# Setup of the CIN kernel reordered: Y computed by pair groups, with W0 and W1 loaded in pieces and the Z assembly rescheduled to match

A Trainium2 kernel in raw Bass, reviewed for correctness before it was run.

## The reference

~~~python
import numpy as np
import jax
import jax.numpy as jnp
def _softmax(x, axis=-1):
    return jax.nn.softmax(x, axis=axis)
def _gelu(x):
    return jax.nn.gelu(x, approximate=True)
def _silu(x):
    return jax.nn.silu(x)
def _sigmoid(x):
    return jax.nn.sigmoid(x)
def _layernorm(x, axis=-1, eps=1e-05):
    m = jnp.mean(x, axis=axis, keepdims=True)
    v = jnp.var(x, axis=axis, keepdims=True)
    return (x - m) / jnp.sqrt(v + eps)
def _scatter_add(tgt, idx, src, axis=0):
    return tgt.at[idx].add(src)
def _segment_sum(src, seg, n):
    return jax.ops.segment_sum(src, seg, n)
kernel_name = 'mk_rec_standalone_d1_rec_r8_6adf0b'
def setup_inputs(seed: int=0):
    np.random.seed(seed)
    _w = jnp.asarray
    def _rec_inputs():
        import jax
        import jax.numpy as jnp
        _rk = jax.random.key(seed)
        r_x = -0.000611745 + 1.00059 * jax.random.normal(jax.random.fold_in(_rk, 1), (512, 39, 64), jnp.float32)
        return r_x
    r_x = _rec_inputs()
    def _L0_rec_setup():
        import jax, jax.numpy as jnp
        import numpy as np
        B, M, D = (1024, 39, 64)
        H1, H2 = (128, 128)
        def _cin_forward(x, Ws):
            x0 = x
            h = x
            outs = []
            for W in Ws:
                h = jnp.einsum('bid,bjd,ijh->bhd', x0, h, W)
                outs.append(h)
            out = jnp.concatenate(outs, axis=1)
            return out.sum(axis=-1)
        key = jax.random.key(seed)
        kx, k0, k1 = jax.random.split(key, 3)
        x = jax.random.normal(kx, (B, M, D), dtype=jnp.float32)
        W0 = jax.random.uniform(k0, (M, M, H1), minval=-0.05, maxval=0.05, dtype=jnp.float32)
        W1 = jax.random.uniform(k1, (M, H1, H2), minval=-0.05, maxval=0.05, dtype=jnp.float32)
        return {'x': x, 'W0': W0, 'W1': W1}
    _L0_rec_all = _L0_rec_setup()
    _L0_rec_in = {k: v for k, v in _L0_rec_all.items() if k in ('W0', 'W1')}
    del _L0_rec_all
    return {'r_x': r_x, 'L0_rec_W0': _L0_rec_in['W0'], 'L0_rec_W1': _L0_rec_in['W1']}
def reference(r_x, L0_rec_W0, L0_rec_W1):
    import jax
    import jax.numpy as jnp
    def _L0_rec_ref(x, W0, W1):
        import jax, jax.numpy as jnp
        import numpy as np
        B, M, D = (1024, 39, 64)
        H1, H2 = (128, 128)
        def _cin_forward(x, Ws):
            x0 = x
            h = x
            outs = []
            for W in Ws:
                h = jnp.einsum('bid,bjd,ijh->bhd', x0, h, W)
                outs.append(h)
            out = jnp.concatenate(outs, axis=1)
            return out.sum(axis=-1)
        return _cin_forward(x, (W0, W1))
    y = _L0_rec_ref(r_x, L0_rec_W0, L0_rec_W1)
    return y
_drawn_inputs = setup_inputs
def setup_inputs(seed=0):
    import zlib
    import numpy as np
    out = dict(_drawn_inputs(seed))
    spreads = {}
    factors = {}
    for name, (base, spread) in spreads.items():
        noise = np.random.default_rng([zlib.crc32(name.encode()), seed]).standard_normal(out[name].shape)
        drawn = base * np.exp(spread * noise) if base else spread * noise
        out[name] = jnp.asarray(drawn.astype(out[name].dtype))
    for name, factor in factors.items():
        out[name] = (out[name] * factor).astype(out[name].dtype)
    return out
~~~

## The kernel before

This version passed the check below.

~~~python
from contextlib import ExitStack
from itertools import product as every
import concourse.bass as bass
from concourse import mybir
F32 = mybir.dt.float32
ALU = mybir.AluOpType
FIELDS = 39
BLOCKS = {"P": (0, 7), "Q": (7, 7), "S": (14, 7), "p": (21, 6), "q": (27, 6), "s": (33, 6), "A": (0, 20), "B": (21, 18)}
LONE = 20
WINDOWS = ["PQB", "QBS", "BSP", "pqA", "qAs", "Asp"]
WIDE = 32
LISTED = 115
SINGLES = 10
PAIRED = LISTED - SINGLES
def block(name):
    first, n = BLOCKS[name]
    return list(range(first, first + n))
def window(w):
    return [f for name in WINDOWS[w] for f in block(name)]
ROW_W = [f for name in "pqAsp" + "PQBSP" for f in block(name)]
ROW_D = [f for name in "PQS" for f in block(name) + block(name)[:3]] + [f for name in "pqs" for f in block(name) + block(name)[:2]]
D_B = len(ROW_D)
ROW_D += block("B")
D_SINGLES = len(ROW_D)
ROW_D += block("p")[3:] + block("P") + block("Q") + block("p")[:3] + block("s")[3:] + block("S") + block("q") + block("s")[:4]
WINDOW_AT = [44, 51, 58, 0, 6, 12]
D_AT = {"P": 0, "Q": 10, "S": 20, "p": 30, "q": 38, "s": 46}
D_LONE = 26
TRIANGLES = [(0, 10, 0, "P"), (1, 10, 1, "Q"), (2, 10, 2, "S"), (0, 49, 3, "p"), (3, 10, 4, "q"), (3, 58, 5, "s")]
RECTANGLES = [
    (1, 38, 1, "P", 0, 7, "Q", 0, 7), (1, 87, 1, "Q", 0, 4, "S", 0, 7), (2, 87, 2, "Q", 4, 7, "S", 0, 7),
    (2, 38, 2, "S", 0, 7, "P", 0, 7), (0, 70, 3, "s", 0, 6, "p", 0, 6), (0, 106, 3, "p", 0, 3, "q", 0, 3),
    (3, 31, 4, "p", 3, 6, "q", 0, 6), (3, 49, 4, "p", 0, 3, "q", 3, 6), (3, 79, 5, "q", 0, 6, "s", 0, 6)]
LONE_LISTS = [(0, 38, 0, 0, 11), (2, 108, 2, 11, 18)]
PARTS = [[(0, 0, 49), (3, 49, 115)], [(1, 0, 115)], [(2, 0, 115)], [(4, 0, 58), (5, 58, 115)]]
def run_slot(n, m):
    if 2 * m <= n:
        return m * n
    return (n - m) * n + m
def w0_pairs():
    pairs = [(a, b) for a in block("P") + block("Q") + block("S") for b in block("B")]
    for x, y in ("PQ", "QS", "SP", "pq", "qs", "sp"):
        pairs += [(f, g) for f in block(x) for g in block(y)]
    for x in "PQSpqs":
        n = len(block(x))
        pairs += [(block(x)[j], block(x)[j + m]) for m in range(n) for j in range(n - m)]
    return pairs
W0_PAIRS = w0_pairs()
Y_WIDTH = len(W0_PAIRS)
Y_COLUMN = {frozenset(pair): c for c, pair in enumerate(W0_PAIRS)}
assert Y_WIDTH == FIELDS * (FIELDS + 1) // 2
def affine(at, counts):
    zero = (0,) * len(counts)
    start = at(*zero)
    steps = [at(*(zero[:k] + (1,) + zero[k + 1:])) - start if n > 1 else 0 for k, n in enumerate(counts)]
    for index in every(*(range(n) for n in counts)):
        assert at(*index) == start + sum(s * i for s, i in zip(steps, index))
    return start, list(zip(steps, counts))
def cin_kernel(nc: bass.Bass, x_w: bass.AP, x_d: bass.AP, w0: bass.AP, w1: bass.AP, c1: bass.AP, out: bass.AP):
    P, ALL_PAIRS, W_WORDS = x_w.shape
    D_WORDS = x_d.shape[2]
    HID = w1.shape[2]
    PAIRS = 64
    UNIT = 8
    FOUR = 4
    BATCHES = ALL_PAIRS // PAIRS
    UNITS = ALL_PAIRS // UNIT
    FOURS = ALL_PAIRS // FOUR
    B = 2 * PAIRS
    BANK = 512
    PROD = 4 * LISTED
    PRODS, WS, DS = 2, 2, 2
    IN_BATCH = PAIRS // UNIT
    EACH = PAIRED // IN_BATCH
    HALVES = [(0, EACH // 2), (EACH // 2, EACH)]
    REST = LISTED - IN_BATCH * EACH
    REST_HALVES = [(0, EACH // 2), (EACH // 2, REST)]
    WORDS = 56832
    assert B == P == HID == 128 and W_WORDS == len(ROW_W) and D_WORDS == len(ROW_D)
    ctx = ExitStack()
    with ctx:
        def sem(name):
            return ctx.enter_context(nc.semaphore(name))
        arena = ctx.enter_context(nc.sbuf_tensor("arena", [P, WORDS], F32))
        used = [0]
        def take(words):
            at = used[0]
            used[0] += words
            assert used[0] <= WORDS
            return at
        def view(start, *dims, rows=(0, P)):
            ap = [[WORDS, rows[1] - rows[0]]] + [[step, count] for step, count in dims]
            return bass.AP(arena, rows[0] * WORDS + start, ap)
        c0 = take(PAIRED * HID)
        s0 = [take(LISTED * B)]
        prod0 = take(PRODS * UNIT * PROD)
        w_0 = take(WS * UNIT * W_WORDS)
        d_0 = take(DS * UNIT * D_WORDS)
        t_0 = take(EACH * B)
        out_sb0 = take(2 * HID)
        ident0 = take(HID)
        c1_0 = take(SINGLES * HID)
        s0.append(take(LISTED * B))
        y0 = c0
        w1_0 = y0 + FIELDS * Y_WIDTH
        assert prod0 <= w1_0 and w1_0 + FIELDS * HID <= w_0
        z0 = s0[1]
        w0_0, w0_second0 = d_0, w_0
        c1_second0 = d_0 + Y_WIDTH
        assert REST <= EACH and w0_second0 + Y_WIDTH <= d_0 and c1_second0 + SINGLES * HID <= out_sb0
        banks = [ctx.enter_context(nc.psum_tensor(f"stage{i}", [P, BANK], F32)) for i in range(6)]
        out_ps = ctx.enter_context(nc.psum_tensor("out_ps", [P, BANK], F32))
        RING = len(banks)
        z_zeroed = sem("z_zeroed")
        ident_zeroed = sem("ident_zeroed")
        ident_ready = sem("ident_ready")
        w0_loaded = sem("w0_loaded")
        w0_ready = sem("w0_ready")
        w1_loaded = [sem(f"w1_loaded{i}") for i in range(3)]
        c1_loaded = sem("c1_loaded")
        c1_ready = sem("c1_ready")
        z_copied = sem("z_copied")
        z_begun = sem("z_begun")
        z_ready = sem("z_ready")
        filled = sem("filled")
        emptied = sem("emptied")
        w_loaded = [sem(f"w_loaded{i}") for i in range(WS)]
        d_loaded = [sem(f"d_loaded{i}") for i in range(DS)]
        prod_ready = sem("prod_ready")
        singles_ready = sem("singles_ready")
        staged = sem("staged")
        weighed = sem("weighed")
        out_free = sem("out_free")
        out_stored = sem("out_stored")
        W1_PIECES = [(0, 6), (6, 18), (18, FIELDS)]
        Y_PARTS = [(0, Y_WIDTH // 2), (Y_WIDTH // 2, Y_WIDTH)]
        Y_BANKS = FIELDS * len(Y_PARTS)
        Y_BANKS_OF = {x: (block(x)[-1] + 1) * len(Y_PARTS) for x in "PQSpqs"}
        TURNS = [(k, min(FOUR, PAIRED - k)) for k in range(0, PAIRED, FOUR)]
        SETUP_BANKS = Y_BANKS + len(TURNS)
        def filled_through_unit(u):
            return SETUP_BANKS + UNIT // FOUR * (u + 1)
        def emptied_through_four(q):
            return SETUP_BANKS + 2 * (q + 1)
        def y_at(f, a, b):
            return y0 + f * Y_WIDTH + Y_COLUMN[frozenset((a, b))]
        def z_at(column, w, slot, i):
            return z0 + (slot - SINGLES) * B + WIDE * column + window(w).index(i)
        def triangle_runs():
            for column, slot, w, x in TRIANGLES:
                fields = block(x)
                for m in range(len(fields)):
                    for part in WINDOWS[w]:
                        yield column, slot + run_slot(len(fields), m), w, x, fields, m, part
        NOT_MET = {("QS", 1, "Q"), ("QS", 2, "P"), ("SP", 2, "S"), ("sp", 3, "q"), ("pq", 3, "p"), ("pq", 4, "s")}
        block_ = ctx.enter_context(nc.Block())
        @block_.gpsimd
        def _(pool):
            nc.gpsimd.memset(view(z0, (1, PAIRED * B)), 0.0).then_inc(z_zeroed, 1)
            ident = view(ident0, (1, HID))
            nc.gpsimd.memset(ident, 0.0).then_inc(ident_zeroed, 1)
            pool.wait_ge(ident_zeroed, 1)
            nc.gpsimd.affine_select(out=ident, in_=ident, compare_op=ALU.not_equal, fill=1.0, base=0,
                                    pattern=[[-1, HID]], channel_multiplier=1).then_inc(ident_ready, 1)
            pool.wait_ge(z_zeroed, 1)
            def own_term(counts, z, y):
                to, to_axes = affine(z, counts)
                at, axes = affine(y, counts)
                return nc.gpsimd.tensor_copy(view(to, *to_axes), view(at, *axes))
            def within_block(letter):
                for column, slot, w, x, fields, m, part in triangle_runs():
                    if part == x == letter:
                        own_term((len(fields) - m, len(fields)),
                                 lambda j, c: z_at(column, w, slot + j, fields[c]),
                                 lambda j, c: y_at(fields[c], fields[j], fields[j + m]))
            def with_second_block(letter):
                for column, slot, w, x, x0, x1, y, g0, g1 in RECTANGLES:
                    if x != letter:
                        continue
                    f, g, n = block(x)[x0:x1], block(y), g1 - g0
                    for m in range(len(g) - g0):
                        done = own_term((x1 - x0, min(g1, len(g) - m) - g0),
                                        lambda a, b: z_at(column, w, slot + a * n + b, g[g0 + b + m]),
                                        lambda a, b: y_at(f[a], g[g0 + b], g[g0 + b + m]))
                return done
            def with_lone():
                for column, slot, w, b0, b1 in LONE_LISTS:
                    for x, y in ("pp", "pq", "ps", "qq", "qs", "ss"):
                        f = [b for b in block(x) if b0 <= b - 21 < b1]
                        if not f:
                            continue
                        at, i = slot + f[0] - 21 - b0, block(y)
                        if x != y:
                            own_term((len(f), len(i)), lambda j, c: z_at(column, w, at + j, i[c]),
                                     lambda j, c: y_at(LONE, f[j], i[c]))
                            continue
                        for m in range(i[-1] - f[0] + 1):
                            own_term((min(len(f), i[-1] - f[0] + 1 - m),), lambda j: z_at(column, w, at + j, f[j] + m),
                                     lambda j: y_at(LONE, f[j], f[j] + m))
            for letter in "PQSpqs":
                pool.wait_ge(emptied, Y_BANKS_OF[letter])
                within_block(letter)
                if letter == "S":
                    with_lone()
                with_second_block(letter).then_inc(z_copied, 1)
            pool.wait_ge(filled, SETUP_BANKS)
            nc.gpsimd.memset(ident, 0.0).then_inc(out_free, 1)
        @block_.sync
        def _(sp):
            sp.dma_start(view(w0_0, (1, Y_WIDTH)), w0[0]).then_inc(w0_loaded, 16)
            sp.dma_start(view(w0_second0, (1, Y_WIDTH)), w0[1]).then_inc(w0_loaded, 16)
            for i, (f0, f1) in enumerate(W1_PIECES):
                sp.dma_start(view(w1_0 + f0 * HID, (HID, f1 - f0), (1, HID)), w1[:, f0:f1, :])\
                    .then_inc(w1_loaded[i], 16)
            sp.dma_start(view(c1_0, (1, SINGLES * HID)), c1[0]).then_inc(c1_loaded, 16)
            sp.dma_start(view(c1_second0, (1, SINGLES * HID)), c1[1]).then_inc(c1_loaded, 16)
            def load_windows(u):
                if u >= WS:
                    sp.wait_ge(filled, filled_through_unit(u - WS))
                sp.dma_start(view(w_0 + u % WS * UNIT * W_WORDS, (W_WORDS, UNIT), (1, W_WORDS)),
                             x_w[:, u * UNIT:(u + 1) * UNIT, :]).then_inc(w_loaded[u % WS], 16)
            def load_listed(u):
                if u >= DS:
                    sp.wait_ge(prod_ready, u - DS + 1)
                    sp.wait_ge(singles_ready, u - DS + 1)
                sp.dma_start(view(d_0 + u % DS * UNIT * D_WORDS, (D_WORDS, UNIT), (1, D_WORDS)),
                             x_d[:, u * UNIT:(u + 1) * UNIT, :]).then_inc(d_loaded[u % DS], 16)
            sp.wait_ge(w0_ready, 1)
            for u in range(WS):
                load_windows(u)
            sp.wait_ge(filled, Y_BANKS)
            sp.wait_ge(c1_ready, 1)
            for u in range(DS):
                load_listed(u)
            for u in range(DS, UNITS):
                load_listed(u)
                load_windows(u)
        @block_.vector
        def _(dve):
            def add(counts, z, first, second):
                to, to_axes = affine(z, counts)
                a, a_axes = affine(first, counts)
                b, b_axes = affine(second, counts)
                return nc.vector.tensor_tensor(view(to, *to_axes), view(a, *a_axes), view(b, *b_axes), ALU.add)
            def rectangles():
                for column, slot, w, x, x0, x1, y, g0, g1 in RECTANGLES:
                    for part in WINDOWS[w]:
                        if part != y and (x + y, w, part) not in NOT_MET:
                            yield column, slot, w, x + y, block(x)[x0:x1], block(y)[g0:g1], part
            def mixed_of_rectangles(pairs):
                for column, slot, w, xy, f, g, part in rectangles():
                    if xy in pairs:
                        i = block(part)
                        add((len(f), len(g), len(i)), lambda a, b, c: z_at(column, w, slot + a * len(g) + b, i[c]),
                            lambda a, b, c: y_at(f[a], g[b], i[c]), lambda a, b, c: y_at(g[b], f[a], i[c]))
            def own_of_rectangles(pairs, letters):
                for column, slot, w, xy, f, g, part in rectangles():
                    for letter in "pqs" if part == "B" else part:
                        if xy in pairs and letter in letters:
                            i = block(letter)
                            def z(a, b, c):
                                return z_at(column, w, slot + a * len(g) + b, i[c])
                            add((len(f), len(g), len(i)), z, z, lambda a, b, c: y_at(i[c], f[a], g[b]))
            def mixed_of_triangles(x0, part0):
                for column, slot, w, x, fields, m, part in triangle_runs():
                    if x == x0 and part == part0 and m:
                        i = block(part)
                        done = add((len(fields) - m, len(i)), lambda j, c: z_at(column, w, slot + j, i[c]),
                                   lambda j, c: y_at(fields[j], fields[j + m], i[c]),
                                   lambda j, c: y_at(fields[j + m], fields[j], i[c]))
                return done
            def own_of_triangles(x0, part0):
                for column, slot, w, x, fields, m, part in triangle_runs():
                    if x == x0 and part == part0:
                        i = block(part)
                        def z(j, c):
                            return z_at(column, w, slot + j, i[c])
                        add((len(fields) - m, len(i)), z,
                            z if m else lambda j, c: y_at(fields[j], fields[j], i[c]),
                            lambda j, c: y_at(i[c], fields[j], fields[j + m]))
            def own_of_sevens(letter):
                i = block(letter)
                for m in range(7):
                    slot = SINGLES + run_slot(7, m)
                    def z(x, j, c):
                        return z_at(x, x, slot + j, i[c])
                    add((3, 7 - m, len(i)), z, z if m else lambda x, j, c: y_at(7 * x + j, 7 * x + j, i[c]),
                        lambda x, j, c: y_at(i[c], 7 * x + j, 7 * x + j + m))
            def own_of_second_block(xy):
                for column, slot, w, x, x0, x1, y, g0, g1 in RECTANGLES:
                    if x + y == xy:
                        f, g, i, n = block(x)[x0:x1], block(y)[g0:g1], block(y), g1 - g0
                        def z(a, b, c):
                            return z_at(column, w, slot + a * n + b, i[c])
                        done = add((x1 - x0, n, len(i)), z, z, lambda a, b, c: y_at(i[c], f[a], g[b]))
                return done
            def own_of_lone(letter):
                i = block(letter)
                for column, slot, w, b0, b1 in LONE_LISTS:
                    def z(b, c):
                        return z_at(column, w, slot + b, i[c])
                    add((b1 - b0, len(i)), z, z, lambda b, c: y_at(i[c], 21 + b0 + b, LONE))
            def products(u):
                dve.wait_ge(d_loaded[u % DS], 16 * (u // DS + 1))
                if u >= PRODS:
                    dve.wait_ge(filled, filled_through_unit(u - PRODS))
                d, to = d_0 + u % DS * UNIT * D_WORDS, prod0 + u % PRODS * UNIT * PROD
                D, T = (D_WORDS, UNIT), (PROD, UNIT)
                mult = nc.vector.tensor_tensor
                for column, slot, w, x in TRIANGLES:
                    n, at, x_at = len(block(x)), to + column * LISTED + slot, d + D_AT[x]
                    whole = (n + 1) // 2
                    mult(view(at, T, (n, whole), (1, n)), view(x_at, D, (0, whole), (1, n)),
                         view(x_at, D, (1, whole), (1, n)), ALU.mult)
                    if n % 2 == 0:
                        mult(view(at + n * n // 2, T, (1, n // 2)), view(x_at, D, (1, n // 2)),
                             view(x_at + n // 2, D, (1, n // 2)), ALU.mult)
                for column, slot, w, b0, b1 in LONE_LISTS:
                    mult(view(to + column * LISTED + slot, T, (1, b1 - b0)), view(d + D_B + b0, D, (1, b1 - b0)),
                         view(d + D_LONE, D, (0, b1 - b0)), ALU.mult)
                for column, slot, w, x, x0, x1, y, g0, g1 in RECTANGLES:
                    done = mult(view(to + column * LISTED + slot, T, (g1 - g0, x1 - x0), (1, g1 - g0)),
                                view(d + D_AT[x] + x0, D, (1, x1 - x0), (0, g1 - g0)),
                                view(d + D_AT[y] + g0, D, (0, x1 - x0), (1, g1 - g0)), ALU.mult)
                done.then_inc(prod_ready, 1)
            dve.wait_ge(w0_loaded, 32)
            w0_all = view(w0_0, (1, Y_WIDTH))
            nc.vector.tensor_tensor(w0_all, w0_all, view(w0_second0, (1, Y_WIDTH)), ALU.add).then_inc(w0_ready, 1)
            dve.wait_ge(c1_loaded, 32)
            c1_all = view(c1_0, (1, SINGLES * HID))
            nc.vector.tensor_tensor(c1_all, c1_all, view(c1_second0, (1, SINGLES * HID)), ALU.add).then_inc(c1_ready, 1)
            dve.wait_ge(z_zeroed, 1)
            SEVENS = ("PQ", "QS", "SP")
            dve.wait_ge(emptied, Y_BANKS_OF["P"])
            mixed_of_triangles("P", "B")
            mixed_of_triangles("P", "Q").then_inc(z_begun, 1)
            dve.wait_ge(emptied, Y_BANKS_OF["Q"])
            mixed_of_rectangles(("PQ",))
            mixed_of_triangles("Q", "B")
            mixed_of_triangles("Q", "S").then_inc(z_begun, 1)
            dve.wait_ge(z_begun, 1)
            own_of_triangles("P", "Q")
            dve.wait_ge(z_copied, 1)
            own_of_second_block("PQ")
            dve.wait_ge(emptied, Y_BANKS_OF["S"])
            mixed_of_rectangles(("QS", "SP"))
            mixed_of_triangles("S", "B")
            mixed_of_triangles("S", "P").then_inc(z_begun, 1)
            dve.wait_ge(z_begun, 3)
            own_of_rectangles(("PQ",), "S")
            own_of_triangles("Q", "S")
            own_of_triangles("S", "P")
            dve.wait_ge(z_copied, 2)
            own_of_second_block("QS")
            dve.wait_ge(emptied, Y_BANKS_OF["p"])
            own_of_rectangles(SEVENS, "p")
            own_of_sevens("p")
            mixed_of_triangles("p", "q")
            mixed_of_triangles("p", "A").then_inc(z_begun, 1)
            dve.wait_ge(z_begun, 4)
            own_of_triangles("p", "A")
            dve.wait_ge(z_copied, 3)
            own_of_second_block("SP")
            own_of_lone("p")
            dve.wait_ge(emptied, Y_BANKS_OF["q"])
            own_of_rectangles(SEVENS, "q")
            own_of_sevens("q")
            own_of_triangles("p", "q")
            mixed_of_rectangles(("pq",))
            mixed_of_triangles("q", "s")
            mixed_of_triangles("q", "A").then_inc(z_begun, 1)
            dve.wait_ge(z_begun, 5)
            own_of_rectangles(("pq",), "A")
            own_of_triangles("q", "A")
            own_of_lone("q")
            dve.wait_ge(z_copied, 4)
            own_of_second_block("pq")
            dve.wait_ge(emptied, Y_BANKS_OF["s"])
            own_of_rectangles(SEVENS, "s")
            own_of_sevens("s")
            own_of_triangles("q", "s")
            own_of_lone("s")
            mixed_of_rectangles(("qs", "sp"))
            mixed_of_triangles("s", "p")
            mixed_of_triangles("s", "A").then_inc(z_begun, 1)
            dve.wait_ge(z_begun, 6)
            own_of_rectangles(("qs", "sp"), "Ap")
            own_of_triangles("s", "A")
            own_of_triangles("s", "p")
            dve.wait_ge(z_copied, 5)
            own_of_second_block("qs")
            dve.wait_ge(z_copied, 6)
            own_of_second_block("sp").then_inc(z_ready, 1)
            dve.wait_ge(z_ready, 1)
            for u in range(UNITS):
                products(u)
        @block_.scalar
        def _(act):
            def singles(u):
                act.wait_ge(d_loaded[u % DS], 16 * (u // DS + 1))
                nc.scalar.copy(view(prod0 + u % PRODS * UNIT * PROD, (PROD, UNIT), (LISTED, 4), (1, SINGLES)),
                               view(d_0 + u % DS * UNIT * D_WORDS + D_SINGLES, (D_WORDS, UNIT), (SINGLES, 4), (1, SINGLES)))\
                    .then_inc(singles_ready, 1)
            g = 0
            for f in range(FIELDS):
                for a, b in Y_PARTS:
                    act.wait_ge(filled, g + 1)
                    nc.scalar.copy(view(y0 + f * Y_WIDTH + a, (1, b - a)), banks[g % RING][:, 0:b - a]).then_inc(emptied, 1)
                    g += 1
            act.wait_ge(z_ready, 1)
            for u in range(PRODS):
                singles(u)
            for k, n in TURNS:
                act.wait_ge(filled, g + 1)
                nc.scalar.copy(view(c0 + k * HID, (1, n * HID)), banks[g % RING][:, 0:n * HID]).then_inc(emptied, 1)
                g += 1
            def take_out(n):
                act.wait_ge(weighed, IN_ALL * (n + 1) if n < BATCHES - 1 else IN_ALL * n + 1)
                if n >= 1:
                    act.wait_ge(out_stored, 16 * n)
                nc.scalar.copy(view(out_sb0, (1, 2 * HID)), out_ps[:, 0:2 * HID]).then_inc(out_free, 1)
                act.wait_ge(out_free, n + 2)
                act.dma_start(out[n * B:(n + 1) * B, :], view(out_sb0, (1, 2 * HID))).then_inc(out_stored, 16)
            def stage(first, a, b, half):
                if half >= 2:
                    act.wait_ge(weighed, half - 1)
                nc.scalar.copy(view(t_0 + a * B, (1, (b - a) * B)), view(first + a * B, (1, (b - a) * B)))\
                    .then_inc(staged, 1)
            IN_ALL = IN_BATCH * len(HALVES) + len(REST_HALVES)
            for q in range(FOURS):
                n, t = divmod(q * FOUR, PAIRS)
                u, v = q * FOUR // UNIT, t // UNIT
                if n >= 1 and t == 0:
                    act.wait_ge(emptied, emptied_through_four(q - 1))
                if n >= 1 and t % UNIT == 0:
                    for i, (a, b) in enumerate(HALVES):
                        half = (n - 1) * IN_ALL + v * len(HALVES) + i
                        stage(s0[(n - 1) % 2] + (SINGLES + v * EACH) * B, a, b, half)
                act.wait_ge(filled, SETUP_BANKS + q + 1)
                for s in range(2):
                    nc.scalar.copy(view(s0[n % 2] + s * PAIRS + t, (B, LISTED), (1, FOUR)),
                                   banks[2 * (q % 2) + s][:, 0:LISTED * FOUR].rearrange("p (n b) -> p n b", b=FOUR))\
                        .then_inc(emptied, 1)
                if (q + 1) * FOUR % UNIT == 0 and u + PRODS < UNITS:
                    singles(u + PRODS)
                if t == PAIRS - FOUR and n >= 1:
                    (a, b), (_, c) = REST_HALVES
                    half, s_at = n * IN_ALL - len(REST_HALVES), s0[(n - 1) % 2]
                    stage(s_at, a, b, half)
                    act.wait_ge(weighed, half)
                    nc.scalar.copy(view(t_0 + b * B, (1, (SINGLES - b) * B)), view(s_at + b * B, (1, (SINGLES - b) * B)))
                    nc.scalar.copy(view(t_0 + SINGLES * B, (1, (c - SINGLES) * B)),
                                   view(s_at + (SINGLES + IN_BATCH * EACH) * B, (1, (c - SINGLES) * B)))\
                        .then_inc(staged, 1)
                    take_out(n - 1)
            take_out(BATCHES - 1)
            act.wait_ge(out_stored, 16 * BATCHES)
        @block_.tensor
        def _(pe):
            def claim(g):
                if g >= RING:
                    pe.wait_ge(emptied, g - RING + 1)
                return banks[g % RING]
            g = 0
            pe.wait_ge(w0_ready, 1)
            for f in range(FIELDS):
                for i, (f0, _) in enumerate(W1_PIECES):
                    if f == f0:
                        pe.wait_ge(w1_loaded[i], 16)
                for a, b in Y_PARTS:
                    nc.tensor.matmul(claim(g)[:, 0:b - a], view(w1_0 + f * HID, (1, HID)), view(w0_0 + a, (1, b - a)),
                                     start=True, stop=True).then_inc(filled, 1)
                    g += 1
            pe.wait_ge(ident_ready, 1)
            pe.wait_ge(z_ready, 1)
            for k, n in TURNS:
                bank = claim(g)
                for m in range(n):
                    done = nc.tensor.transpose(bank[:, m * HID:(m + 1) * HID], view(z0 + (k + m) * B, (1, B)),
                                               view(ident0, (1, HID)))
                done.then_inc(filled, 1)
                g += 1
            ORDER = [(0, 0), (3, 0), (0, 1), (3, 1), (1, 0), (2, 0)]
            def sum_four(unit_place, half, four_place):
                for r in range(FOUR):
                    t = half * FOUR + r
                    for column, part in ORDER:
                        w, a, b = PARTS[column][part]
                        for s in range(2):
                            rows = (s * P // 2, (s + 1) * P // 2)
                            done = nc.tensor.matmul(
                                banks[2 * four_place + s][WIDE * column:WIDE * (column + 1), 0:LISTED * FOUR]
                                .rearrange("p (n b) -> p b n", b=FOUR)[:, r, a:b],
                                view(w_0 + (unit_place * UNIT + t) * W_WORDS + WINDOW_AT[w], (1, WIDE), rows=rows),
                                view(prod0 + (unit_place * UNIT + t) * PROD + column * LISTED + a, (1, b - a), rows=rows),
                                start=True, stop=True)
                done.then_inc(filled, 1)
            def begin_out():
                nothing = view(ident0, (1, HID))
                nc.tensor.matmul(out_ps[:, 0:2 * HID], nothing, view(ident0, (0, 2), (1, HID)), start=True, stop=False,
                                 skip_group_check=True)
            def weigh(s_at, c_at, single, stop=False):
                return nc.tensor.matmul(out_ps[:, 0:HID] if single else out_ps[:, HID:2 * HID], view(s_at, (1, B)),
                                        view(c_at, (1, HID)), start=False, stop=stop, skip_group_check=True)
            def weigh_staged(v, a, b):
                for k in range(a, b):
                    done = weigh(t_0 + k * B, c0 + k * HID + v * (EACH * HID), False)
                done.then_inc(weighed, 1)
            def weigh_rest(s_at, last_at, a, b):
                for k in range(a, b):
                    if k < SINGLES:
                        done = weigh(s_at + k * B, c1_0 + k * HID, True)
                    else:
                        done = weigh(last_at, c0 + (PAIRED - 1) * HID, False, stop=True)
                return done
            def turn(w_wanted, unit_wanted, banks_wanted, behind):
                for v in range(PRODS):
                    pe.wait_ge(w_loaded[v], w_wanted)
                    pe.wait_ge(prod_ready, unit_wanted)
                    pe.wait_ge(singles_ready, unit_wanted)
                    pe.reg_add(unit_wanted, unit_wanted, 1)
                    for half in range(2):
                        pe.wait_ge(emptied, banks_wanted)
                        pe.reg_add(banks_wanted, banks_wanted, 2)
                        sum_four(v, half, half)
                    behind(v)
                pe.reg_add(w_wanted, w_wanted, 16)
            pe.wait_ge(emptied, SETUP_BANKS)
            with pe.register("w_wanted") as w_wanted, pe.register("unit_wanted") as unit_wanted, \
                    pe.register("banks_wanted") as banks_wanted, pe.register("staged_wanted") as staged_wanted, \
                    pe.register("out_wanted") as out_wanted:
                pe.reg_mov(w_wanted, 16)
                pe.reg_mov(unit_wanted, 1)
                pe.reg_mov(banks_wanted, emptied_through_four(-2))
                pe.reg_mov(staged_wanted, 1)
                pe.reg_mov(out_wanted, 1)
                with pe.Fori(0, IN_BATCH // PRODS):
                    turn(w_wanted, unit_wanted, banks_wanted, lambda v: None)
                pe.wait_ge(c1_ready, 1)
                def staged_half():
                    pe.wait_ge(staged, staged_wanted)
                    pe.reg_add(staged_wanted, staged_wanted, 1)
                with pe.Fori(1, BATCHES):
                    pe.wait_ge(out_free, out_wanted)
                    pe.reg_add(out_wanted, out_wanted, 1)
                    begin_out()
                    with pe.Fori(0, IN_BATCH, PRODS) as first:
                        def weigh_unit(v):
                            for a, b in HALVES:
                                staged_half()
                                weigh_staged(first + v, a, b)
                        turn(w_wanted, unit_wanted, banks_wanted, weigh_unit)
                    for a, b in REST_HALVES:
                        staged_half()
                        weigh_rest(t_0, t_0 + SINGLES * B, a, b).then_inc(weighed, 1)
            s_at = s0[(BATCHES - 1) % 2]
            pe.wait_ge(out_free, BATCHES)
            begin_out()
            pe.wait_ge(emptied, emptied_through_four(FOURS - 1))
            for k in range(IN_BATCH * EACH):
                weigh(s_at + (SINGLES + k) * B, c0 + k * HID, False)
            weigh_rest(s_at, s_at + (LISTED - 1) * B, 0, REST).then_inc(weighed, 1)
def kernel(r_x, L0_rec_W0, L0_rec_W1):
    import numpy as _np
    import concourse.bacc as _bacc
    from concourse import mybir as _mybir
    from concourse.bass_utils import run_bass_kernel_spmd as _run
    x, w0, w1 = (_np.asarray(a) for a in (r_x, L0_rec_W0, L0_rec_W1))
    batch, fields, dim = x.shape
    hid = w0.shape[2]
    f32 = _np.float32
    by_row = x.reshape(batch // 128, 2, 64, fields, dim).transpose(1, 4, 0, 2, 3).reshape(2 * dim, batch // 2, fields)
    lists = _np.zeros((2, hid, Y_WIDTH), f32)
    for c, (f, g) in enumerate(W0_PAIRS):
        lists[0, :, c] = w0[f, g]
        if f != g:
            lists[1, :, c] = w0[g, f]
    c1, met = _np.zeros((2, 128, SINGLES, hid), f32), set()
    for column in range(4):
        w = PARTS[column][0][0]
        for slot in range(SINGLES):
            f = ROW_D[D_SINGLES + column * SINGLES + slot]
            for row, i in enumerate(window(w)):
                if frozenset((f, i)) not in met:
                    met.add(frozenset((f, i)))
                    c1[0, WIDE * column + row, slot] = w0[f, i]
                    if f != i:
                        c1[1, WIDE * column + row, slot] = w0[i, f]
    assert len(met) == fields * (fields + 1) // 2
    laid_out = (("x_w", by_row[:, :, ROW_W]), ("x_d", by_row[:, :, ROW_D]), ("w0", lists),
                ("w1", w1.transpose(1, 0, 2)), ("c1", c1.reshape(2, 128, -1)))
    nc = _bacc.Bacc("TRN2", target_bir_lowering=False, num_devices=1, dynamic_dma_scratch_size=1024)
    arrays, args = {}, []
    for name, a in laid_out:
        a = _np.ascontiguousarray(a)
        arrays[f"in_{name}"] = a
        args.append(nc.dram_tensor(f"in_{name}", a.shape, _mybir.dt.from_np(a.dtype), kind="ExternalInput").ap())
    out_shape = (batch, w0.shape[2] + w1.shape[2])
    args.append(nc.dram_tensor("out", out_shape, _mybir.dt.float32, kind="ExternalOutput").ap())
    cin_kernel(nc, *args)
    r = _run(nc, [arrays], core_ids=[0])
    return r.results[0]["out"]
~~~

## The change

The 780 field pairs are split into three groups: AA (231), BB (171) and AB (378). Y is then computed group by group in the order of `Y_STEPS`, with two fields sharing a PSUM bank wherever two group widths fit. W0 arrives in two pieces, so the first Y matmuls can start once the AA columns have landed and been summed, while the rest is still loading. VectorE and GpSimd assemble Z in the same order, each step waiting only for the Y group it reads, so that assembly overlaps more of the matmuls and evacuations.

~~~diff
--- before.py
+++ after.py
@@ -36,20 +36,22 @@
 def run_slot(n, m):
     if 2 * m <= n:
         return m * n
     return (n - m) * n + m
-def w0_pairs():
-    pairs = [(a, b) for a in block("P") + block("Q") + block("S") for b in block("B")]
-    for x, y in ("PQ", "QS", "SP", "pq", "qs", "sp"):
-        pairs += [(f, g) for f in block(x) for g in block(y)]
-    for x in "PQSpqs":
-        n = len(block(x))
-        pairs += [(block(x)[j], block(x)[j + m]) for m in range(n) for j in range(n - m)]
+def pairs_within(blocks):
+    x, y, z = blocks
+    pairs = [(f, g) for a, b in (x + y, y + z, z + x) for f in block(a) for g in block(b)]
+    for a in blocks:
+        n = len(block(a))
+        pairs += [(block(a)[j], block(a)[j + m]) for m in range(n) for j in range(n - m)]
     return pairs
-W0_PAIRS = w0_pairs()
+GROUPS = {"AA": pairs_within("PQS"), "BB": pairs_within("pqs"), "AB": [(a, b) for a in range(LONE + 1) for b in block("B")]}
+W0_PAIRS = GROUPS["AA"] + GROUPS["BB"] + GROUPS["AB"]
 Y_WIDTH = len(W0_PAIRS)
 Y_COLUMN = {frozenset(pair): c for c, pair in enumerate(W0_PAIRS)}
 assert Y_WIDTH == FIELDS * (FIELDS + 1) // 2
+Y_STEPS = [("AA", x) for x in "PQS"] + [("BB", x) for x in "pqs"] + [("AB", x) for x in "pqs"] \
+    + [("BB", x) for x in "PQS"] + [("AB", x) for x in "PQS"] + [("AA", x) for x in "pqs"]
 def affine(at, counts):
     zero = (0,) * len(counts)
     start = at(*zero)
     steps = [at(*(zero[:k] + (1,) + zero[k + 1:])) - start if n > 1 else 0 for k, n in enumerate(counts)]
@@ -131,14 +133,19 @@
         staged = sem("staged")
         weighed = sem("weighed")
         out_free = sem("out_free")
         out_stored = sem("out_stored")
-        W1_PIECES = [(0, 6), (6, 18), (18, FIELDS)]
-        Y_PARTS = [(0, Y_WIDTH // 2), (Y_WIDTH // 2, Y_WIDTH)]
-        Y_BANKS = FIELDS * len(Y_PARTS)
-        Y_BANKS_OF = {x: (block(x)[-1] + 1) * len(Y_PARTS) for x in "PQSpqs"}
+        W0_PIECES = [(0, len(GROUPS["AA"])), (len(GROUPS["AA"]), Y_WIDTH)]
+        W1_PIECES = [(0, 7), (7, 21), (21, FIELDS)]
+        Y_BANKS, Y_BANKS_THROUGH = [], {}
+        for group, x in Y_STEPS:
+            at, n = Y_COLUMN[frozenset(GROUPS[group][0])], len(GROUPS[group])
+            together = BANK // n
+            for k in range(0, len(block(x)), together):
+                Y_BANKS.append((at, n, block(x)[k:k + together]))
+            Y_BANKS_THROUGH[group, x] = len(Y_BANKS)
         TURNS = [(k, min(FOUR, PAIRED - k)) for k in range(0, PAIRED, FOUR)]
-        SETUP_BANKS = Y_BANKS + len(TURNS)
+        SETUP_BANKS = len(Y_BANKS) + len(TURNS)
         def filled_through_unit(u):
             return SETUP_BANKS + UNIT // FOUR * (u + 1)
         def emptied_through_four(q):
             return SETUP_BANKS + 2 * (q + 1)
@@ -190,29 +197,37 @@
                         if not f:
                             continue
                         at, i = slot + f[0] - 21 - b0, block(y)
                         if x != y:
-                            own_term((len(f), len(i)), lambda j, c: z_at(column, w, at + j, i[c]),
+                            done = own_term((len(f), len(i)), lambda j, c: z_at(column, w, at + j, i[c]),
                                      lambda j, c: y_at(LONE, f[j], i[c]))
                             continue
                         for m in range(i[-1] - f[0] + 1):
-                            own_term((min(len(f), i[-1] - f[0] + 1 - m),), lambda j: z_at(column, w, at + j, f[j] + m),
+                            done = own_term((min(len(f), i[-1] - f[0] + 1 - m),), lambda j: z_at(column, w, at + j, f[j] + m),
                                      lambda j: y_at(LONE, f[j], f[j] + m))
-            for letter in "PQSpqs":
-                pool.wait_ge(emptied, Y_BANKS_OF[letter])
-                within_block(letter)
-                if letter == "S":
-                    with_lone()
-                with_second_block(letter).then_inc(z_copied, 1)
+                return done
+            for group, letters in (("AA", "PQS"), ("BB", "pqs")):
+                for letter in letters:
+                    pool.wait_ge(emptied, Y_BANKS_THROUGH[group, letter])
+                    within_block(letter)
+                    with_second_block(letter).then_inc(z_copied, 1)
+            pool.wait_ge(emptied, Y_BANKS_THROUGH["BB", "S"])
+            with_lone().then_inc(z_copied, 1)
             pool.wait_ge(filled, SETUP_BANKS)
             nc.gpsimd.memset(ident, 0.0).then_inc(out_free, 1)
         @block_.sync
         def _(sp):
-            sp.dma_start(view(w0_0, (1, Y_WIDTH)), w0[0]).then_inc(w0_loaded, 16)
-            sp.dma_start(view(w0_second0, (1, Y_WIDTH)), w0[1]).then_inc(w0_loaded, 16)
-            for i, (f0, f1) in enumerate(W1_PIECES):
-                sp.dma_start(view(w1_0 + f0 * HID, (HID, f1 - f0), (1, HID)), w1[:, f0:f1, :])\
-                    .then_inc(w1_loaded[i], 16)
+            def load_w0(a, b):
+                sp.dma_start(view(w0_0 + a, (1, b - a)), w0[0][:, a:b]).then_inc(w0_loaded, 16)
+                sp.dma_start(view(w0_second0 + a, (1, b - a)), w0[1][:, a:b]).then_inc(w0_loaded, 16)
+            def load_w1(i):
+                f0, f1 = W1_PIECES[i]
+                sp.dma_start(view(w1_0 + f0 * HID, (HID, f1 - f0), (1, HID)), w1[:, f0:f1, :]).then_inc(w1_loaded[i], 16)
+            load_w0(*W0_PIECES[0])
+            load_w1(0)
+            load_w1(1)
+            load_w0(*W0_PIECES[1])
+            load_w1(2)
             sp.dma_start(view(c1_0, (1, SINGLES * HID)), c1[0]).then_inc(c1_loaded, 16)
             sp.dma_start(view(c1_second0, (1, SINGLES * HID)), c1[1]).then_inc(c1_loaded, 16)
             def load_windows(u):
                 if u >= WS:
@@ -224,12 +239,12 @@
                     sp.wait_ge(prod_ready, u - DS + 1)
                     sp.wait_ge(singles_ready, u - DS + 1)
                 sp.dma_start(view(d_0 + u % DS * UNIT * D_WORDS, (D_WORDS, UNIT), (1, D_WORDS)),
                              x_d[:, u * UNIT:(u + 1) * UNIT, :]).then_inc(d_loaded[u % DS], 16)
-            sp.wait_ge(w0_ready, 1)
+            sp.wait_ge(w0_ready, len(W0_PIECES))
             for u in range(WS):
                 load_windows(u)
-            sp.wait_ge(filled, Y_BANKS)
+            sp.wait_ge(filled, len(Y_BANKS))
             sp.wait_ge(c1_ready, 1)
             for u in range(DS):
                 load_listed(u)
             for u in range(DS, UNITS):
@@ -246,22 +261,24 @@
                 for column, slot, w, x, x0, x1, y, g0, g1 in RECTANGLES:
                     for part in WINDOWS[w]:
                         if part != y and (x + y, w, part) not in NOT_MET:
                             yield column, slot, w, x + y, block(x)[x0:x1], block(y)[g0:g1], part
-            def mixed_of_rectangles(pairs):
+            def mixed_of_rectangles(pairs, part0):
                 for column, slot, w, xy, f, g, part in rectangles():
-                    if xy in pairs:
+                    if xy in pairs and part == part0:
                         i = block(part)
-                        add((len(f), len(g), len(i)), lambda a, b, c: z_at(column, w, slot + a * len(g) + b, i[c]),
+                        done = add((len(f), len(g), len(i)), lambda a, b, c: z_at(column, w, slot + a * len(g) + b, i[c]),
                             lambda a, b, c: y_at(f[a], g[b], i[c]), lambda a, b, c: y_at(g[b], f[a], i[c]))
+                return done
             def own_of_rectangles(pairs, letters):
                 for column, slot, w, xy, f, g, part in rectangles():
                     for letter in "pqs" if part == "B" else part:
                         if xy in pairs and letter in letters:
                             i = block(letter)
                             def z(a, b, c):
                                 return z_at(column, w, slot + a * len(g) + b, i[c])
-                            add((len(f), len(g), len(i)), z, z, lambda a, b, c: y_at(i[c], f[a], g[b]))
+                            done = add((len(f), len(g), len(i)), z, z, lambda a, b, c: y_at(i[c], f[a], g[b]))
+                return done
             def mixed_of_triangles(x0, part0):
                 for column, slot, w, x, fields, m, part in triangle_runs():
                     if x == x0 and part == part0 and m:
                         i = block(part)
@@ -322,76 +339,79 @@
                     done = mult(view(to + column * LISTED + slot, T, (g1 - g0, x1 - x0), (1, g1 - g0)),
                                 view(d + D_AT[x] + x0, D, (1, x1 - x0), (0, g1 - g0)),
                                 view(d + D_AT[y] + g0, D, (0, x1 - x0), (1, g1 - g0)), ALU.mult)
                 done.then_inc(prod_ready, 1)
-            dve.wait_ge(w0_loaded, 32)
-            w0_all = view(w0_0, (1, Y_WIDTH))
-            nc.vector.tensor_tensor(w0_all, w0_all, view(w0_second0, (1, Y_WIDTH)), ALU.add).then_inc(w0_ready, 1)
+            for i, (a, b) in enumerate(W0_PIECES):
+                dve.wait_ge(w0_loaded, 32 * (i + 1))
+                piece = view(w0_0 + a, (1, b - a))
+                nc.vector.tensor_tensor(piece, piece, view(w0_second0 + a, (1, b - a)), ALU.add).then_inc(w0_ready, 1)
+            dve.wait_ge(z_zeroed, 1)
+            def y_in(group, x):
+                dve.wait_ge(emptied, Y_BANKS_THROUGH[group, x])
+            y_in("AA", "P")
+            mixed_of_triangles("P", "Q").then_inc(z_begun, 1)
+            y_in("AA", "Q")
+            mixed_of_rectangles(("PQ",), "S")
+            mixed_of_triangles("Q", "S").then_inc(z_begun, 1)
+            dve.wait_ge(z_begun, 1)
+            own_of_triangles("P", "Q")
+            y_in("AA", "S")
+            mixed_of_triangles("S", "P").then_inc(z_begun, 1)
+            dve.wait_ge(z_begun, 2)
+            own_of_rectangles(("PQ",), "S")
+            own_of_triangles("Q", "S")
+            dve.wait_ge(z_begun, 3)
+            own_of_triangles("S", "P")
+            y_in("BB", "p")
+            mixed_of_triangles("p", "q").then_inc(z_begun, 1)
+            y_in("BB", "q")
+            mixed_of_triangles("q", "s").then_inc(z_begun, 1)
+            dve.wait_ge(z_begun, 4)
+            own_of_triangles("p", "q")
+            y_in("BB", "s")
+            mixed_of_rectangles(("qs",), "p")
+            mixed_of_triangles("s", "p").then_inc(z_begun, 1)
+            dve.wait_ge(z_begun, 5)
+            own_of_triangles("q", "s")
+            dve.wait_ge(z_begun, 6)
+            own_of_rectangles(("qs",), "p")
+            own_of_triangles("s", "p")
             dve.wait_ge(c1_loaded, 32)
             c1_all = view(c1_0, (1, SINGLES * HID))
             nc.vector.tensor_tensor(c1_all, c1_all, view(c1_second0, (1, SINGLES * HID)), ALU.add).then_inc(c1_ready, 1)
-            dve.wait_ge(z_zeroed, 1)
-            SEVENS = ("PQ", "QS", "SP")
-            dve.wait_ge(emptied, Y_BANKS_OF["P"])
+            y_in("AB", "p")
+            mixed_of_triangles("p", "A")
+            y_in("AB", "q")
+            mixed_of_rectangles(("pq",), "A")
+            mixed_of_triangles("q", "A")
+            y_in("AB", "s")
+            mixed_of_rectangles(("qs", "sp"), "A")
+            mixed_of_triangles("s", "A").then_inc(z_begun, 1)
+            for i, xy in enumerate(("PQ", "QS", "SP", "pq", "qs", "sp")):
+                dve.wait_ge(z_copied, i + 1)
+                own_of_second_block(xy)
+            y_in("BB", "S")
+            dve.wait_ge(z_begun, 7)
+            own_of_rectangles(("pq", "qs", "sp"), "A")
+            for x in "pqs":
+                own_of_triangles(x, "A")
+            y_in("AB", "P")
             mixed_of_triangles("P", "B")
-            mixed_of_triangles("P", "Q").then_inc(z_begun, 1)
-            dve.wait_ge(emptied, Y_BANKS_OF["Q"])
-            mixed_of_rectangles(("PQ",))
+            y_in("AB", "Q")
+            mixed_of_rectangles(("PQ",), "B")
             mixed_of_triangles("Q", "B")
-            mixed_of_triangles("Q", "S").then_inc(z_begun, 1)
-            dve.wait_ge(z_begun, 1)
-            own_of_triangles("P", "Q")
-            dve.wait_ge(z_copied, 1)
-            own_of_second_block("PQ")
-            dve.wait_ge(emptied, Y_BANKS_OF["S"])
-            mixed_of_rectangles(("QS", "SP"))
-            mixed_of_triangles("S", "B")
-            mixed_of_triangles("S", "P").then_inc(z_begun, 1)
-            dve.wait_ge(z_begun, 3)
-            own_of_rectangles(("PQ",), "S")
-            own_of_triangles("Q", "S")
-            own_of_triangles("S", "P")
-            dve.wait_ge(z_copied, 2)
-            own_of_second_block("QS")
-            dve.wait_ge(emptied, Y_BANKS_OF["p"])
-            own_of_rectangles(SEVENS, "p")
-            own_of_sevens("p")
-            mixed_of_triangles("p", "q")
-            mixed_of_triangles("p", "A").then_inc(z_begun, 1)
-            dve.wait_ge(z_begun, 4)
-            own_of_triangles("p", "A")
-            dve.wait_ge(z_copied, 3)
-            own_of_second_block("SP")
-            own_of_lone("p")
-            dve.wait_ge(emptied, Y_BANKS_OF["q"])
-            own_of_rectangles(SEVENS, "q")
-            own_of_sevens("q")
-            own_of_triangles("p", "q")
-            mixed_of_rectangles(("pq",))
-            mixed_of_triangles("q", "s")
-            mixed_of_triangles("q", "A").then_inc(z_begun, 1)
-            dve.wait_ge(z_begun, 5)
-            own_of_rectangles(("pq",), "A")
-            own_of_triangles("q", "A")
-            own_of_lone("q")
-            dve.wait_ge(z_copied, 4)
-            own_of_second_block("pq")
-            dve.wait_ge(emptied, Y_BANKS_OF["s"])
-            own_of_rectangles(SEVENS, "s")
-            own_of_sevens("s")
-            own_of_triangles("q", "s")
-            own_of_lone("s")
-            mixed_of_rectangles(("qs", "sp"))
-            mixed_of_triangles("s", "p")
-            mixed_of_triangles("s", "A").then_inc(z_begun, 1)
-            dve.wait_ge(z_begun, 6)
-            own_of_rectangles(("qs", "sp"), "Ap")
-            own_of_triangles("s", "A")
-            own_of_triangles("s", "p")
-            dve.wait_ge(z_copied, 5)
-            own_of_second_block("qs")
-            dve.wait_ge(z_copied, 6)
-            own_of_second_block("sp").then_inc(z_ready, 1)
+            y_in("AB", "S")
+            mixed_of_rectangles(("QS", "SP"), "B")
+            mixed_of_triangles("S", "B").then_inc(z_begun, 1)
+            dve.wait_ge(z_copied, 7)
+            for x in "pqs":
+                own_of_lone(x)
+            dve.wait_ge(z_begun, 8)
+            for x in "pqs":
+                y_in("AA", x)
+                own_of_sevens(x)
+                done = own_of_rectangles(("PQ", "QS", "SP"), x)
+            done.then_inc(z_ready, 1)
             dve.wait_ge(z_ready, 1)
             for u in range(UNITS):
                 products(u)
         @block_.scalar
@@ -401,13 +421,13 @@
                 nc.scalar.copy(view(prod0 + u % PRODS * UNIT * PROD, (PROD, UNIT), (LISTED, 4), (1, SINGLES)),
                                view(d_0 + u % DS * UNIT * D_WORDS + D_SINGLES, (D_WORDS, UNIT), (SINGLES, 4), (1, SINGLES)))\
                     .then_inc(singles_ready, 1)
             g = 0
-            for f in range(FIELDS):
-                for a, b in Y_PARTS:
-                    act.wait_ge(filled, g + 1)
-                    nc.scalar.copy(view(y0 + f * Y_WIDTH + a, (1, b - a)), banks[g % RING][:, 0:b - a]).then_inc(emptied, 1)
-                    g += 1
+            for at, n, fields in Y_BANKS:
+                act.wait_ge(filled, g + 1)
+                nc.scalar.copy(view(y0 + fields[0] * Y_WIDTH + at, (Y_WIDTH, len(fields)), (1, n)),
+                               banks[g % RING][:, 0:len(fields) * n].rearrange("p (f n) -> p f n", n=n)).then_inc(emptied, 1)
+                g += 1
             act.wait_ge(z_ready, 1)
             for u in range(PRODS):
                 singles(u)
             for k, n in TURNS:
@@ -462,16 +482,21 @@
                     pe.wait_ge(emptied, g - RING + 1)
                 return banks[g % RING]
             g = 0
             pe.wait_ge(w0_ready, 1)
-            for f in range(FIELDS):
-                for i, (f0, _) in enumerate(W1_PIECES):
-                    if f == f0:
-                        pe.wait_ge(w1_loaded[i], 16)
-                for a, b in Y_PARTS:
-                    nc.tensor.matmul(claim(g)[:, 0:b - a], view(w1_0 + f * HID, (1, HID)), view(w0_0 + a, (1, b - a)),
-                                     start=True, stop=True).then_inc(filled, 1)
-                    g += 1
+            pieces = 0
+            for at, n, fields in Y_BANKS:
+                if at == W0_PIECES[1][0] and fields[0] == BLOCKS["p"][0]:
+                    pe.wait_ge(w0_ready, len(W0_PIECES))
+                while pieces < len(W1_PIECES) and W1_PIECES[pieces][0] <= fields[-1]:
+                    pe.wait_ge(w1_loaded[pieces], 16)
+                    pieces += 1
+                bank = claim(g)
+                for k, f in enumerate(fields):
+                    done = nc.tensor.matmul(bank[:, k * n:(k + 1) * n], view(w1_0 + f * HID, (1, HID)),
+                                            view(w0_0 + at, (1, n)), start=True, stop=True)
+                done.then_inc(filled, 1)
+                g += 1
             pe.wait_ge(ident_ready, 1)
             pe.wait_ge(z_ready, 1)
             for k, n in TURNS:
                 bank = claim(g)
~~~

## The check

The check is the build for the chip, then a run in the instruction-level simulator with its race detector on. The run must end, and the outputs must be finite and agree with the reference within bounds. The ways it can end:

A. it passes
B. a data race: two accesses to the same memory (SBUF, PSUM or DRAM) that nothing orders, a PSUM bank conflict among them
C. a semaphore race: a wait that different increments can meet, or an increment or clear that is not ordered with a wait and can change what the wait sees
D. deadlock or hang: instructions wait on each other for ever, whether the build finds the cycle, the simulator stops, or the run times out
E. NaN or inf turns up in an output or on the way
F. wrong values: finite, but they differ from the reference by more than the check allows
G. a read of memory that was never written or still holds another tile's data, or an access out of bounds
H. the build refuses the kernel: no space, an operand or instruction that the hardware rules do not allow, or a check of the builder such as low-precision accumulation
I. the chip stops the program with an error

## The review, before the run

**W0 loading, the place that deserves the least trust.** `load_w0` is called twice. Each call issues two DMAs, all with `.then_inc(w0_loaded, 16)`. The SP queue issues `load_w0(*W0_PIECES[0])`, `load_w1(0)`, `load_w1(1)`, `load_w0(*W0_PIECES[1])` with no wait between them. Four transfers can therefore be in flight on one semaphore whose final value is 64.

VectorE waits `dve.wait_ge(w0_loaded, 32 * (i + 1))`. At i = 0 that is 32, which is meant to say that both AA transfers have landed. Nothing ties those 32 counts to the first two DMAs. One AA transfer plus one transfer of the second piece gives 32, and so do partial counts from all four.

The Trainium skill's DMA page says that completion is not FIFO per issuing engine, and that two in-flight DMAs sharing one semaphore can let an early wait pass. The in-place add on columns 0 to 230 could then read bytes that have not arrived.

The earlier version had two DMAs on `w0_loaded` and one wait for the full 32, so every increment was needed. The other streamed loads avoid the pattern:
- `w1_loaded` has one semaphore per piece.
- `w_loaded` and `d_loaded` have one semaphore per slot, and a slot is reissued only after its consumer is done.
- `c1_loaded` is waited at its full total of 32.

The second wait, 64, is sound. The one at 32 is not.

**Bank counts.** AA and BB hold two fields per bank (462 and 342 columns), and AB holds one. The steps give 12 + 9 + 18 + 12 + 21 + 9 = 81 banks. With 27 turns, `SETUP_BANKS` is 108. PE and ScalarE walk the same `Y_BANKS` list with the same `g`, and `filled` is attached to the bank's last matmul. The main loop starts after `pe.wait_ge(emptied, SETUP_BANKS)`, so the changed ring phase does no harm. Two start/stop matmuls on disjoint columns of one bank accumulate nothing.

**W0 and W1 on PE.** The first BB bank has `at` = 231 and `fields[0]` = 21, so the wait for `w0_ready` 2 fires before any column of the second piece is read. The W1 pieces break at 7 and 21, and the `while` loop waits each one in before its first field.

**Y availability.** Each term was checked against its step.
- `mixed_of_rectangles(("PQ",), "S")` reads fields P and Q in AA, both waited for.
- The own A terms read fields 0 to 19 in BB, after `y_in("BB", "S")`.
- `own_of_lone` reads fields p, q, s in AB, already in.
- `own_of_sevens` reads AA of the letter just waited for.
- GpSimd's `with_lone` reads field 20 in BB, after its own wait.

**Z ordering on VectorE.** The eight `z_begun` increments match the waits 1 to 8, and every mixed write precedes the increment its own term waits for. `z_copied` reaches 7. The second blocks wait 1 to 6 in GpSimd's order, and the lone terms wait 7. The same rectangle and triangle parts are covered as before. No helper returns an unbound `done`.

**Reused memory.** Windows overwrite `w0_second0` only after `w0_ready` 2. Listed data overwrites `w0_0` and `c1_second0` after `filled` 81 and `c1_ready`. Products, singles and `c0` overwrite Y and W1 after `z_ready`, which follows all 81 evacuations and all GpSimd copies.

**Layout and build.** Rectangles, triangle runs and the AB block keep their internal order, so the `affine` assertions hold. The host builds `lists` from the same `W0_PAIRS`. Sizes and arithmetic precision are unchanged.

**Deadlock.** ScalarE finishes all Y copies before it waits for `z_ready`. The c1 loads are issued before any SP wait. No cycle was found.

Only the shared `w0_loaded` stays open. The kernel passes if the detector treats DMAs of one queue as completing in order.

A 0.20, B 0.07, C 0.66, D 0.01, E 0.01, F 0.02, G 0.01, H 0.02, I 0.00

Forecast: C

## The result

The version failed with a semaphore race.

~~~text
SemaphoreRace: DVE (I-356) waits for semaphore $103 w0_loaded >= 32, which can be met by SP (I-187) (incremented it to 16), SP (I-188) (incremented it to 32) and also by SP (I-191) (incremented it to 48), SP (I-192) (incremented it to 64): on hardware the wait may pass after either.
~~~

## The repair

A later version passed the same check. Against the failing version:

~~~diff
--- before.py
+++ after.py
@@ -116,7 +116,7 @@
         z_zeroed = sem("z_zeroed")
         ident_zeroed = sem("ident_zeroed")
         ident_ready = sem("ident_ready")
-        w0_loaded = sem("w0_loaded")
+        w0_loaded = [sem(f"w0_loaded{i}") for i in range(2)]
         w0_ready = sem("w0_ready")
         w1_loaded = [sem(f"w1_loaded{i}") for i in range(3)]
         c1_loaded = sem("c1_loaded")
@@ -216,16 +216,17 @@
             nc.gpsimd.memset(ident, 0.0).then_inc(out_free, 1)
         @block_.sync
         def _(sp):
-            def load_w0(a, b):
-                sp.dma_start(view(w0_0 + a, (1, b - a)), w0[0][:, a:b]).then_inc(w0_loaded, 16)
-                sp.dma_start(view(w0_second0 + a, (1, b - a)), w0[1][:, a:b]).then_inc(w0_loaded, 16)
+            def load_w0(i):
+                a, b = W0_PIECES[i]
+                sp.dma_start(view(w0_0 + a, (1, b - a)), w0[0][:, a:b]).then_inc(w0_loaded[i], 16)
+                sp.dma_start(view(w0_second0 + a, (1, b - a)), w0[1][:, a:b]).then_inc(w0_loaded[i], 16)
             def load_w1(i):
                 f0, f1 = W1_PIECES[i]
                 sp.dma_start(view(w1_0 + f0 * HID, (HID, f1 - f0), (1, HID)), w1[:, f0:f1, :]).then_inc(w1_loaded[i], 16)
-            load_w0(*W0_PIECES[0])
+            load_w0(0)
             load_w1(0)
             load_w1(1)
-            load_w0(*W0_PIECES[1])
+            load_w0(1)
             load_w1(2)
             sp.dma_start(view(c1_0, (1, SINGLES * HID)), c1[0]).then_inc(c1_loaded, 16)
             sp.dma_start(view(c1_second0, (1, SINGLES * HID)), c1[1]).then_inc(c1_loaded, 16)
@@ -341,7 +342,7 @@
                                 view(d + D_AT[y] + g0, D, (0, x1 - x0), (1, g1 - g0)), ALU.mult)
                 done.then_inc(prod_ready, 1)
             for i, (a, b) in enumerate(W0_PIECES):
-                dve.wait_ge(w0_loaded, 32 * (i + 1))
+                dve.wait_ge(w0_loaded[i], 32)
                 piece = view(w0_0 + a, (1, b - a))
                 nc.vector.tensor_tensor(piece, piece, view(w0_second0 + a, (1, b - a)), ALU.add).then_inc(w0_ready, 1)
             dve.wait_ge(z_zeroed, 1)
~~~

## Why

**The fault.** `load_w0` gives both of its transfers the same increment: `.then_inc(w0_loaded, 16)`. The failing version calls it twice on the SP queue, in this order:

- `load_w0(*W0_PIECES[0])`
- `load_w1(0)`
- `load_w1(1)`
- `load_w0(*W0_PIECES[1])`

No wait stands between these calls, so all four W0 transfers can be in flight at once, and together they raise `w0_loaded` to 64.

VectorE waits with `dve.wait_ge(w0_loaded, 32 * (i + 1))`. At i = 0 the target is 32, half the total. The wait is meant to say that both transfers of columns 0 to 230 have landed, but it only says that 32 increments have arrived from any of the four.

**How the message comes about.** The six DMAs in the order above fit six consecutive SP numbers:

- I-187 and I-188 are the two transfers of the first piece, raising the count to 16 and 32.
- I-189 and I-190 are then the two `load_w1` transfers, which use other semaphores.
- I-191 and I-192 are the two transfers of the second piece, raising the count to 48 and 64.

The wait I-356 needs 32, and any two of the four W0 transfers can supply it. The tool's numbers 16, 32, 48 and 64 are the running total in issue order. Its objection is that this order is not guaranteed on hardware.

Had the wait passed early, the in-place add could read columns of `w0_0` or `w0_second0` that had not arrived. A late transfer into `w0_0` could also overwrite the sum. The message reports only the ambiguous wait; it shows no wrong value.

The wait for 64 at i = 1 is sound, because it is the full total. The version before the change had two transfers and one wait for 32, also the full total, and it passed.

**The repair.** `w0_loaded = [sem(f"w0_loaded{i}") for i in range(2)]` makes one semaphore per piece. `load_w0(i)` increments `w0_loaded[i]`, and VectorE waits with `dve.wait_ge(w0_loaded[i], 32)`.

Each semaphore now receives exactly 2 × 16 = 32, and its only wait asks for all of it. The wait cannot pass until both transfers of that piece are complete, whatever order the pieces land in. This cures the race and does not merely silence the check. The issue order and the early start on the first piece are kept.

The move from `load_w0(a, b)` to an index, with `a, b = W0_PIECES[i]` inside and the calls `load_w0(0)` and `load_w0(1)`, only brings the semaphore's index to hand. Nothing else in the kernel changes. Since the repaired version passed, the new Y order, the bank counts and the rescheduled Z assembly needed no correction for this check.

**Not settled.** The output of the failing version is not shown, so it is not known whether any simulated run would have read late data.

## On a chip

The fault can do harm on a chip: the first add could run on W0 columns that have not landed, or have its sum overwritten by a late transfer, giving wrong AA columns of Y. This rests on the Trainium skill's DMA page, which says that completion is not FIFO per issuing engine and reports stale reads measured on trn2 when two in-flight DMAs shared a semaphore. How often these particular transfers would finish in the harmful order is not shown.

## The review in hindsight

The review was right. The deciding step was to set the first wait's target against the semaphore's final total: "Four transfers can therefore be in flight on one semaphore whose final value is 64", and then "Nothing ties those 32 counts to the first two DMAs."

It separated this wait from the sound ones by the same arithmetic: `c1_loaded` and the second wait on `w0_loaded` ask for the full total. It also noted that the other streams have their own semaphores per piece or slot. The repair gives W0 that same form.

Its one reservation, that the kernel passes "if the detector treats DMAs of one queue as completing in order", was closed by the run. The detector names all four SP transfers of one queue as able to meet the wait.

## What to carry to other kernels

When one load is split into pieces so that work can start early, compare each wait with the semaphore's total over all transfers that may be in flight. A wait below that total does not say which transfers have landed, even when all of them were issued in order from one queue. Give each piece its own semaphore and wait for its full count. A wait that was sound when it asked for everything can become a race when the same semaphore serves a second piece.
